# A change to a kernel

A Trainium2 kernel in raw Bass. Each change is traced through the code before it is run; then its result is given, and at the end why.

## The inputs

From the reference program:

~~~python
kernel_name = 'mk_audio_tower_d1_tok_audfeat768_r4_da238d'
~~~

The reference program's inputs, by name, type and shape:

~~~text
x: float32 [64, 256, 192]
L0_tok_W_w: float32 [192, 192]
L0_tok_W_b: float32 [192]
L0_tok_b: float32 [192]
L0_tok_V_w: float32 [1, 192]
L0_tok_V_b: float32 [1]
L0_tok_P_w: float32 [192, 192]
L0_tok_P_b: float32 [192]
L0_attn_basis_w: float32 [64, 192]
L0_attn_core: float32 [64, 64]
L0_attn_head_residual: float32 [12, 64, 64]
L0_attn_value_w: float32 [192, 192]
L0_attn_value_b: float32 [192]
L0_ffn_gate_weight: float32 [8, 192]
L0_ffn_gate_bias: float32 [8]
L0_ffn_w1: float32 [8, 128, 192]
L0_ffn_w2: float32 [8, 192, 128]
L0_ffn_w3: float32 [8, 128, 192]
L0_ffn_sw1: float32 [128, 192]
L0_ffn_sw2: float32 [192, 128]
L0_ffn_sw3: float32 [128, 192]
~~~

## The kernel

This version passes the check below. Parts that the changes do not touch are left out, as marked.

~~~python
import numpy as np
import concourse.bass as bass
from concourse import mybir
from contextlib import ExitStack
F32 = mybir.dt.float32
F16 = mybir.dt.float16
I32 = mybir.dt.int32
ALU = mybir.AluOpType
ACT = mybir.ActivationFunctionType
AX = mybir.AxisListType
B, S, D = 64, 256, 192
PL, STRIDE = 4, 2
P = (S - PL) // STRIDE + 1
NH, R = 12, 64
HD = D // NH
HV = HD + 1
U = 4
NU = NH // U
UW = U * P
E, TOPK, G = 8, 2, 4
I = 128
NE = E + 1
CUT = D + 1 - 128
# ... lines 24 to 28 left out
def on(n):
    return not isinstance(n, int) or 0 <= n < B
def later(n, k):
    return not isinstance(n, int) or n >= k
def it_first(it, first):
    return isinstance(it, int) and it == first
def walk(eng, step):
    for it in range(HEAD):
        step(it, it % 2)
    with eng.Fori(HEAD // 2, TAIL // 2) as pair:
        for odd in range(2):
            step(2 * pair + odd, odd)
    for it in range(TAIL, LAST):
        step(it, it % 2)
def windows(x):
    return bass.AP(tensor=x.tensor, offset=0, ap=[[S * D, B], [STRIDE * D, P], [1, PL * D]])
def audio_tower(nc, x, w_tok, b_tok, v_tok, vb_tok, p_tok, attn_w, attn_vb, core, head_res,
                gate_w, gate_b, w1, w3, w2, eye, shift, out):
    with ExitStack() as ctx:
# ... lines 48 to 58 left out
        value_b = sb("value_b", [128, D])
        gate_bias = sb("gate_bias", [128, E])
        eye_s = sb("eye_s", [128, 128])
        eye16 = sb("eye16", [128, 128], F16)
        shift_s = sb("shift_s", [128, 128])
        w2_s = sb("w2_s", [128, NE, D])
        AW = 128 + D
        attn_hi = sb("attn_hi", [128, 3, AW], F16)
        attn_lo = sb("attn_lo", [128, 2, AW], F16)
        gate_hi = sb("gate_hi", [128, 3, E], F16)
        gate_lo = sb("gate_lo", [128, 2, E], F16)
# ... lines 70 to 80 left out
        NSC = 6
        BASIS, VALUE, GATE, HEADS, W1, W3 = range(NSC)
        amax = sb("amax", [128, NSC])
        amax_all = sb("amax_all", [128, NSC])
        power = sb("power", [128, NSC])
# ... lines 86 to 93 left out
        wins = sb("wins", [P, 2, PL, D])
        xT = sb("xT", [128, 2, 4 * 128])
        th = sb("th", [128, 2, 2 * D])
        score = sb("score", [128, 2, 2])
        win_max = sb("win_max", [P, 1])
        win_d = sb("win_d", [P, PL])
        win_e = sb("win_e", [P, PL])
        win_z = sb("win_z", [P, 1])
        win_r = sb("win_r", [P, 1])
        win_w = sb("win_w", [P, 2, PL])
        half = sb("half", [P, 2, D])
        pooled = sb("pooled", [P, 2, D + 1])
        pooledT = sb("pooledT", [128, 2, 2 * P])
        res = sb("res", [P, B, D])
# ... lines 108 to 113 left out
        z1 = sb("z1", [P, 2, 2 * D], F16)
        z2 = sb("z2", [P, 2, 2 * D], F16)
        z1T = sb("z1T", [128, 2, 3, P], F16)
        z2T = sb("z2T", [128, B, 3, P], F16)
        lat_a = sb("lat_a", [128, 2, P], F16)
        lat_b = sb("lat_b", [128, 2, P], F16)
        vals = sb("vals", [P, 2, NH, HV])
# ... lines 121 to 125 left out
        max_hl = sb("max_hl", [P, 2, 2 * NH], F16)
        max_hlT = sb("max_hlT", [2 * NH, 2, P], F16)
        probs = sb("probs", [P, 2, UW])
        ctxT = sb("ctxT", [128, 2, NU * P])
        recip = sb("recip", [P, NH])
        att = sb("att", [P, 2, D])
        logits = sb("logits", [P, B, E])
# ... lines 133 to 135 left out
        tok_bank, pool_bank, lat_bank, turn_bank = (bank(n) for n in ("tok_b", "pool_b", "lat_b_", "turn_b"))
        q_bank, max_bank, s_bank, ctx_bank = (bank(n) for n in ("q_bank", "max_b", "s_bank", "ctx_b"))
        banks = [tok_bank, pool_bank, lat_bank, turn_bank, q_bank, max_bank, s_bank, ctx_bank]
        lat16 = lat_bank[:, :].bitcast(F16)
        turn16 = turn_bank[:, :].bitcast(F16)
        s = {n: sem(n) for n in (
# ... lines 142 to 149 left out
            "score_part", "score_done", "win_max_done", "win_d_done", "win_z_done", "win_r_done",
            "win_w_done", "stats1", "mv1", "xn1", "stats2", "mv2", "xn2", "z1T_copied", "lat_lo",
            "val_done", "q_lo", "max_done", "maxT_copied", "recip_done", "att_done", "logits_copied",
            "vpe1", "rstd1", "z1_hi", "z1_done", "vpe2", "rstd2", "z2_hi", "z2_done", "lat_b_done",
            "prod_done", "half_done", "pooled_done", "neg_done", "max_hi", "max_hl_done", "res_done",
# ... lines 155 to 159 left out
        def _(sp):
            for dst, src in ((w_tok_s[:], w_tok), (b_tok_s[96:128, :], b_tok), (v_tok_s[:], v_tok),
                             (vb_s[:], vb_tok), (p_tok_s[:], p_tok), (eye_s[:], eye), (shift_s[:], shift)):
                sp.dma_start(dst, src).then_inc(s["tok_params"], 16)
            for dst, src in ((attn_raw, attn_w), (value_b[:], attn_vb), (gate_raw[:], gate_w),
                             (gate_bias[:], gate_b)):
                sp.dma_start(dst, src).then_inc(s["attn_params"], 16)
            sp.dma_start(head_raw, head_res).then_inc(s["head_params"], 16)
# ... lines 168 to 189 stand in the diff
                if isinstance(it, int) and it == 3:
                    sp.wait_ge(s["ffn_ready"], 1)
                    sp.dma_start(stage[:], w3).then_inc(s["w3_params"], 16)
            walk(sp, step)
            with sp.Fori(0, NG) as g:
                sp.wait_ge(s["acc_done"], NE * (g + 1))
                sp.dma_start(out[bass.ts(g, TB), :, :].rearrange("b p d -> p b d"),
                             res[:, bass.ts(g, TB), :]).then_inc(s["stored"], 16)
            sp.wait_ge(s["stored"], 16 * NG)
        @block.gpsimd
        def _(pool):
            for m, (place, value) in enumerate((
                    (pairs[:, :, :, D:D + 1], 1.0), (pooled[:, :, D:D + 1], 1.0), (vals[:, :, :, HD:HV], 1.0),
                    (q_b[R:128, :, :], 0.0), (lat_b[R:128, :, :], 0.0), (lat_b[R:R + 2, :, :], SHIFT),
# ... lines 204 to 209 left out
            def norm_scale(n, k, mv_done, vpe_done, rstd_done):
                pool.wait_ge(mv_done, n + 1)
                pool.tensor_tensor(vpe[:, k, :], mv[:, k, 1:2], eps[0:P, :], ALU.add).then_inc(vpe_done, 1)
                pool.wait_ge(vpe_done, n + 1)
                pool.tensor_tensor(rstd[:, k, :], vpe[:, k, :], minus_half[0:P, :],
                                   ALU.pow).then_inc(rstd_done, 1)
            def split_norm(n, k, par, z, xn_done, hi_done, lo_done, readers):
                pool.wait_ge(xn_done, n + 1)
                if later(n, 2):
                    pool.wait_ge(readers, n - 1)
                pool.tensor_tensor(z[:, par, 0:D], xn[:, k, :], zero[0:P, :].to_broadcast([P, D]),
                                   ALU.add).then_inc(hi_done, 1)
                pool.wait_ge(hi_done, n + 1)
                pool.tensor_tensor(z[:, par, D:2 * D], xn[:, k, :], z[:, par, 0:D],
                                   ALU.subtract).then_inc(lo_done, 1)
# ... lines 225 to 233 stand in the diff
                                       ALU.mult).then_inc(s["neg_done"], 1)
                    pool.wait_ge(s["neg_done"], j + 1)
                    if later(j, 2):
                        pool.wait_ge(s["maxT_psum"], j - 1)
                    pool.tensor_tensor(max_hl[:, par, 0:NH], neg_max[:], zero[0:P, :].to_broadcast([P, NH]),
                                       ALU.add).then_inc(s["max_hi"], 1)
# ... lines 240 to 274 stand in the diff
                    pool.partition_all_reduce(amax_all[:, c:c + 1], amax[:, c:c + 1], 128,
                                              bass.bass_isa.ReduceOp.absmax).then_inc(s["amax_done"], 1)
            walk(pool, step)
        @block.scalar
        def _(act):
            def step(it, par):
                t, a, z, j, k, l = (it - m for m in range(1, 7))
                odd = 1 - par
                def query_hi(u):
                    if not on(j):
                        return
                    act.wait_ge(s["q_psum"], NU * j + u + 1)
                    act.activation(q_a[:, par, u * UW:(u + 1) * UW], q_bank[:, 0:UW],
                                   ACT.Copy).then_inc(s["q_hi"], 1)
                def exps(u):
                    if not on(k):
                        return
                    act.wait_ge(s["s_psum"], NU * k + u + 1)
                    if later(k, 1) or u >= 2:
# ... lines 294 to 344 stand in the diff
            def silus(n, half_):
                act.wait_ge(s["h1_psum"], n + 1)
                if not isinstance(n, int) or n >= 2:
                    act.wait_ge(s["inner_done"], n - 1)
                act.activation(silu[:, half_, :], banks[half_][:, 0:TB * P], ACT.Silu,
                               scale=power[:, W1:W1 + 1]).then_inc(s["silu_done"], 1)
# ... lines 351 to 356 left out
        def _(dve):
# ... lines 358 to 373 left out
            dve.tensor_tensor(w_tok_s[96:128, 1, :], w_tok_s[96:128, 1, :], b_tok_s[96:128, :],
                              ALU.add).then_inc(s["tok_ready"], 1)
# ... lines 376 to 386 left out
            biggest(HEADS, head_raw, AX.XY).then_inc(s["amax_part"], 1)
# ... lines 388 to 398 left out
            dve.tensor_scalar(gate_scale[:], power[:, GATE:GATE + 1], 0.5, None,
                              ALU.mult).then_inc(s["attn_ready"], 1)
            def prepare_ffn(c, params, hi, lo):
                dve.wait_ge(params, 16)
                raw = stage[:].rearrange("p (a n) -> p a n", a=3)
                biggest(c, raw[:, 0:2, :], AX.XY).then_inc(s["amax_part"], 1)
                dve.wait_ge(s["amax_done"], c - 2)
                scale_of(c, c + 1)
                for tile in range(3):
                    dve.tensor_scalar(hi[:, tile, :], raw[:, tile, :], inverse[:, c:c + 1], None,
                                      ALU.mult).then_inc(s["w_hi"], 1)
                    dve.wait_ge(s["w_hi"], 3 * (c - W1) + tile + 1)
                for tile in range(2):
                    last = dve.scalar_tensor_tensor(lo[:, tile, :], raw[:, tile, :], inverse[:, c:c + 1],
                                                    hi[:, tile, :], ALU.mult, ALU.subtract)
                last.then_inc(s["ffn_ready"], 1)
            def norm_stats(n, k, stats_done):
                dve.bn_stats(stats[:, k, :], res[:, n, :]).then_inc(stats_done, 1)
                dve.wait_ge(stats_done, n + 1)
                dve.memset(after_stats[:], 0.0)
            def norm_mean(k, mv_done):
                dve.bn_aggr(mv[:, k, :], stats[:, k, :]).then_inc(mv_done, 1)
            def normed(n, k, rstd_done, xn_done, split_done):
                dve.wait_ge(rstd_done, n + 1)
                if later(n, 1):
                    dve.wait_ge(split_done, n)
                dve.tensor_scalar(xn[:, k, :], res[:, n, :], mv[:, k, 0:1], rstd[:, k, :],
                                  ALU.subtract, ALU.mult).then_inc(xn_done, 1)
            def step(it, par):
                t, a, z, j, k, l = (it - m for m in range(1, 7))
                odd = 1 - par
                def query_lo(u):
                    if not on(j):
                        return
                    dve.wait_ge(s["q_hi"], NU * j + u + 1)
                    dve.tensor_tensor(q_b[0:R, par, u * UW:(u + 1) * UW], q_bank[0:R, 0:UW],
                                      q_a[0:R, par, u * UW:(u + 1) * UW], ALU.subtract).then_inc(s["q_lo"], 1)
                def maxima(u):
                    if not on(j):
                        return
                    dve.wait_ge(s["max_psum"], NU * j + u + 1)
                    if u == 0 and later(j, 2):
                        dve.wait_ge(s["neg_done"], j - 1)
# ... lines 442 to 453 stand in the diff
                        dve.wait_ge(s["win_psum"], t - 1)
                    for c in range(2):
                        dve.tensor_tensor_reduce(
                            out=th[:, odd, c * D:(c + 1) * D], in0=th[:, odd, c * D:(c + 1) * D], in1=v_tok_s[:], scale=1.0,
                            scalar=vb_s[:, 0:1], op0=ALU.mult, op1=ALU.add,
# ... lines 459 to 523 stand in the diff
                    prepare_ffn(W3, s["w3_params"], w3_hi, w3_lo)
            walk(dve, step)
            sizes = (("sig", E), ("biased", E), ("masked", E), ("rank", E), ("cmp", E),
                     ("group", G), ("group_rank", G), ("group_cmp", G), ("norm", 1))
            room, at = {}, 0
            for name, width in sizes:
                room[name] = stage[0:P, at:at + B * width].rearrange("p (b e) -> p b e", e=width)
                at += B * width
# ... lines 532 to 566 left out
            def inners(n, half_):
# ... lines 568 to 571 left out
                dve.scalar_tensor_tensor(inner[:, half_, :], banks[2 + half_][:, 0:TB * P], power[:, W3:W3 + 1],
                                         silu[:, half_, :], ALU.mult, ALU.mult).then_inc(s["inner_done"], 1)
# ... lines 574 to 600 left out
        def _(pe):
            def mm(out_, lhsT, rhs, start=True, stop=True):
                return pe.matmul(out_, lhsT, rhs, start=start, stop=stop)
            def split_product(out_, left, right):
                terms = [(0, 0), (1, 0), (2, 0), (0, 1), (1, 1)]
                for m, (tile, lo) in enumerate(terms):
                    last = mm(out_, left(tile, lo), right(tile, lo), start=(m == 0), stop=(m == len(terms) - 1))
                return last
            def norm_transposes(dst16, z, par):
                for c in range(3):
                    last = pe.transpose(dst16[:, c * 128:c * 128 + P], z[:, par, c * 128:(c + 1) * 128],
                                        eye16[0:P, 0:P])
                return last
            def step(it, par):
                t, a, z, j, k, l = (it - m for m in range(1, 7))
                odd = 1 - par
# ... lines 617 to 622 stand in the diff
                        o = q_bank[:, h * P:(h + 1) * P]
                        mm(o, head_hi[:, u * U + h, :], lat_a[:, par, :], stop=False)
                        last = mm(o, head_lo[:, u * U + h, :], lat_a[:, par, :], start=False)
                    last.then_inc(s["q_psum"], 1)
                def max_scores(u):
# ... lines 628 to 634 stand in the diff
                        last = mm(max_bank[0:P, h * P:(h + 1) * P], q_a[:, par, c:c + P], lat_a[:, par, :])
                    last.then_inc(s["max_psum"], 1)
                def scores(u):
                    if not on(k):
# ... lines 639 to 644 stand in the diff
                    cols = slice(u * UW, (u + 1) * UW)
                    mm(s_bank[0:P, 0:UW], lat_a[:, odd, :], q_a[:, odd, cols], stop=False)
                    mm(s_bank[0:P, 0:UW], lat_b[:, odd, :], q_b[:, odd, cols],
                       start=False).then_inc(s["s_psum"], 1)
                def weighted(u):
                    if not on(k):
                        return
                    pe.wait_ge(s["exp_done"], NU * k + u + 1)
                    if u == 0 and later(k, 1):
                        pe.wait_ge(s["ctxT_copied"], k)
                    for h in range(U):
                        last = pe.matmul(ctx_bank[32 * h:32 * h + HV, u * P:(u + 1) * P],
# ... lines 657 to 662 stand in the diff
                        pe.wait_ge(s["tok_ready"], 1)
                    pe.wait_ge(s["pairs_in"], 16 * (t + 1))
                    if later(t, 1):
                        pe.wait_ge(s["tanh_done"], t)
                    for c in range(2):
                        for tile, at in enumerate((0, CUT)):
# ... lines 669 to 675 stand in the diff
                        for tile in range(2):
                            o = (2 * c + tile) * 128
# ... lines 678 to 755 stand in the diff
                                ("ffn_ready", 2), ("w2_params", 16)):
                pe.wait_ge(s[name], count)
            def up(n, g, e, half_):
                z = z2T[:, bass.ts(g, TB), :, :]
                cols = slice(e * I, (e + 1) * I)
                for first, hi, lo, read, done in ((0, w1_hi, w1_lo, "silu_done", "h1_psum"),
# ... lines 762 to 764 left out
                    split_product(banks[first + half_][:, 0:TB * P],
                                  lambda tile, low: (lo if low else hi)[:, tile, cols],
                                  lambda tile, low: z[:, :, tile, :]).then_inc(s[done], 1)
            def down(n, e, half_):
# ... lines 769 to 771 left out
                for b in range(TB):
                    y = banks[4 + 2 * half_ + b // 2][0:P, (b % 2) * 256:(b % 2) * 256 + D]
                    last = mm(y, inner[:, half_, b * P:(b + 1) * P], w2_s[:, e, :])
                last.then_inc(s["y_psum"], 1)
# ... lines 776 to 821 left out
        "core": np.tile(v["L0_attn_core"], (2, 2)),
# ... lines 823 to 841 left out
~~~

## The check

Each version is built for the chip and then run in the instruction-level simulator with its race detector on. The run must end, and the outputs must be finite and agree with the reference within bounds. A version can fail by a data race, a semaphore race, a deadlock, NaN or inf, wrong values, a read of memory that it has not written, or a refusal by the build. The simulator fills memory that was never written with NaN and refuses most reads of bytes that still belong to an earlier tile. The race detector takes semaphore waits and drains, with what follows from them, as order. Queue order serves between TensorE's matmuls and transposes, except in the row-tile case below; on another engine it does not order a compute instruction's write after an earlier compute instruction's read, whatever the distance. It also counts as data races, when nothing orders them, two engines on one PSUM bank and 32-partition quadrant, reads included; two matmuls from different row tiles of one tiling mode into one bank and quadrant; and two Pool instructions in which different Q7 cores both read or both write the same 16 partitions, the cores being counted from each operand's start partition. A wait on an engine's compute instruction covers its earlier compute instructions. Most reads of SBUF or PSUM bytes last written under another tensor's name are refused, padding included.

## Change 1, to the kernel above

~~~diff
--- before.py
+++ after.py
@@ -168,22 +168,21 @@
             sp.dma_start(core_raw, core).then_inc(s["head_params"], 16)
             sp.dma_start(w2_s[:], w2).then_inc(s["w2_params"], 16)
             def step(it, par):
-                n = it
+                n, w, j = it, it - 1, it - 4
+                if on(w):
+                    if later(w, 1):
+                        sp.wait_ge(s["half_done"], w)
+                    sp.dma_start(wins[:, 1 - par, :, :].rearrange("p l d -> p (l d)"),
+                                 windows(x)[w, :, :]).then_inc(s["wins_in"], 16)
                 if on(n):
                     if later(n, 1):
                         sp.wait_ge(s["xT_psum"], n)
                     sp.dma_start(pairs[:, par, :, 0:D],
                                  x[n, :, :].rearrange("(q c) d -> q c d", c=2)).then_inc(s["pairs_in"], 16)
-                j = it - 4
                 if on(j):
                     sp.wait_ge(s["maxT_copied"], j + 1)
                     sp.dma_start(q_b[R:R + 2, par, :].rearrange("r (h n) -> r h n", h=NH),
                                  max_hlT[:, par, :]).then_inc(s["max_rows_in"], 16)
-                if on(n):
-                    if later(n, 1):
-                        sp.wait_ge(s["half_done"], n)
-                    sp.dma_start(wins[:, par, :, :].rearrange("p l d -> p (l d)"),
-                                 windows(x)[n, :, :]).then_inc(s["wins_in"], 16)
                 if isinstance(it, int) and it == 1:
                     sp.wait_ge(s["attn_ready"], 1)
                     sp.dma_start(stage[:], w1).then_inc(s["w1_params"], 16)
@@ -225,9 +224,28 @@
             def step(it, par):
                 t, a, z, j, k, l = (it - m for m in range(1, 7))
                 odd = 1 - par
+                if on(z):
+                    norm_scale(z, 0, s["mv1"], s["vpe1"], s["rstd1"])
                 if on(l):
-                    norm_scale(l, 1, s["mv2"], s["vpe2"], s["rstd2"])
                     split_norm(l, 1, par, z2, s["xn2"], s["z2_hi"], s["z2_done"], s["z2T_psum"])
+                if on(z):
+                    split_norm(z, 0, odd, z1, s["xn1"], s["z1_hi"], s["z1_done"], s["z1T_psum"])
+                if on(a):
+                    pool.wait_ge(s["win_w_done"], a + 1)
+                    pool.wait_ge(s["wins_in"], 16 * (a + 1))
+                    pool.tensor_tensor(wins[:, par, :, :], wins[:, par, :, :],
+                                       win_w[:, par, :].unsqueeze(2).to_broadcast([P, PL, D]),
+                                       ALU.mult).then_inc(s["prod_done"], 1)
+                    pool.wait_ge(s["prod_done"], a + 1)
+                    if later(a, 1):
+                        pool.wait_ge(s["pooled_done"], a)
+                    pool.tensor_tensor(half[:], wins[:, par, 0:2, :], wins[:, par, 2:4, :],
+                                       ALU.add).then_inc(s["half_done"], 1)
+                    pool.wait_ge(s["half_done"], a + 1)
+                    if later(a, 2):
+                        pool.wait_ge(s["pooledT_psum"], a - 1)
+                    pool.tensor_tensor(pooled[:, par, 0:D], half[:, 0, :], half[:, 1, :],
+                                       ALU.add).then_inc(s["pooled_done"], 1)
                 if on(j):
                     pool.wait_ge(s["max_done"], NU * (j + 1))
                     pool.tensor_tensor(neg_max[:], row_max[:, par, :], unshift[0:P, :].to_broadcast([P, NH]),
@@ -240,35 +258,17 @@
                     pool.wait_ge(s["max_hi"], j + 1)
                     pool.tensor_tensor(max_hl[:, par, NH:2 * NH], neg_max[:], max_hl[:, par, 0:NH],
                                        ALU.subtract).then_inc(s["max_hl_done"], 1)
-                if on(a):
-                    norm_scale(a, 0, s["mv1"], s["vpe1"], s["rstd1"])
-                    split_norm(a, 0, par, z1, s["xn1"], s["z1_hi"], s["z1_done"], s["z1T_psum"])
-                if on(k):
-                    pool.wait_ge(s["att_done"], k + 1)
-                    pool.tensor_tensor(res[:, k, :], res[:, k, :], att[:, odd, :],
-                                       ALU.add).then_inc(s["res_done"], 1)
                 if on(z):
                     pool.wait_ge(s["lat_hi"], z + 1)
                     if later(z, 2):
                         pool.wait_ge(s["s_psum"], NU * (z - 1))
                     pool.tensor_tensor(lat_b[0:R, odd, :], lat_a[0:R, odd, :], zero[0:R, :].to_broadcast([R, P]),
                                        ALU.add).then_inc(s["lat_b_done"], 1)
-                if on(t):
-                    pool.wait_ge(s["win_w_done"], t + 1)
-                    pool.wait_ge(s["wins_in"], 16 * (t + 1))
-                    pool.tensor_tensor(wins[:, odd, :, :], wins[:, odd, :, :],
-                                       win_w[:, odd, :].unsqueeze(2).to_broadcast([P, PL, D]),
-                                       ALU.mult).then_inc(s["prod_done"], 1)
-                    pool.wait_ge(s["prod_done"], t + 1)
-                    if later(t, 1):
-                        pool.wait_ge(s["pooled_done"], t)
-                    pool.tensor_tensor(half[:], wins[:, odd, 0:2, :], wins[:, odd, 2:4, :],
-                                       ALU.add).then_inc(s["half_done"], 1)
-                    pool.wait_ge(s["half_done"], t + 1)
-                    if later(t, 2):
-                        pool.wait_ge(s["pooledT_psum"], t - 1)
-                    pool.tensor_tensor(pooled[:, odd, 0:D], half[:, 0, :], half[:, 1, :],
-                                       ALU.add).then_inc(s["pooled_done"], 1)
+                if on(k):
+                    pool.wait_ge(s["att_done"], k + 1)
+                    pool.tensor_tensor(res[:, k, :], res[:, k, :], att[:, odd, :],
+                                       ALU.add).then_inc(s["res_done"], 1)
+                    norm_scale(k, 1, s["mv2"], s["vpe2"], s["rstd2"])
                 if isinstance(it, int) and it in (1, 3):
                     c = 4 + it // 2
                     pool.wait_ge(s["amax_part"], c - 2)
@@ -294,51 +294,63 @@
                         act.wait_ge(s["ctx_psum"], NU * k + u - 1)
                     act.activation(probs[:, (odd + u) % 2, :], s_bank[0:P, 0:UW], ACT.Exp,
                                    scale=exp_scale[0:P, :]).then_inc(s["exp_done"], 1)
+                query_hi(0)
+                if on(a):
+                    act.wait_ge(s["win_d_done"], a + 1)
+                    act.activation(win_e[:], win_d[:], ACT.Exp).then_inc(s["win_exp"], 1)
+                if it_first(it, 5):
+                    act.wait_ge(s["attn_ready"], 1)
+                exps(0)
+                query_hi(1)
+                exps(1)
+                if on(l):
+                    act.wait_ge(s["z2T_psum"], l + 1)
+                    act.activation(z2T[:, l, :, :], turn16[:, 0:384].rearrange("p (c n) -> p c n", c=3)[:, :, 0:P],
+                                   ACT.Copy).then_inc(s["z2T_copied"], 1)
+                query_hi(2)
+                if on(z):
+                    act.wait_ge(s["z1T_psum"], z + 1)
+                    act.activation(z1T[:, odd, :, :], lat16[:, 0:384].rearrange("p (c n) -> p c n", c=3)[:, :, 0:P],
+                                   ACT.Copy).then_inc(s["z1T_copied"], 1)
+                exps(2)
                 if on(t):
                     act.wait_ge(s["xT_psum"], t + 1)
                     if later(t, 2):
                         act.wait_ge(s["tok_psum"], t - 1)
                     act.activation(xT[:, odd, :], tok_bank[:, :], ACT.Copy).then_inc(s["xT_copied"], 1)
-                query_hi(0)
-                if on(t):
-                    act.wait_ge(s["tok_psum"], t + 1)
-                    if later(t, 2):
-                        act.wait_ge(s["score_done"], t - 1)
-                    act.activation(th[:, odd, :], tok_bank[:, 0:2 * D], ACT.Tanh).then_inc(s["tanh_done"], 1)
-                query_hi(1)
-                if it_first(it, 5):
-                    act.wait_ge(s["attn_ready"], 1)
-                exps(0)
-                if on(t):
-                    act.wait_ge(s["win_d_done"], t + 1)
-                    act.activation(win_e[:], win_d[:], ACT.Exp).then_inc(s["win_exp"], 1)
-                if on(l):
-                    act.wait_ge(s["z2T_psum"], l + 1)
-                    act.activation(z2T[:, l, :, :], turn16[:, 0:384].rearrange("p (c n) -> p c n", c=3)[:, :, 0:P],
-                                   ACT.Copy).then_inc(s["z2T_copied"], 1)
-                query_hi(2)
-                exps(1)
+                if on(z):
+                    act.wait_ge(s["lat_psum"], z + 1)
+                    if later(z, 2):
+                        act.wait_ge(s["s_psum"], NU * (z - 1))
+                    act.activation(lat_a[:, odd, :], lat_bank[:, 0:P], ACT.Copy).then_inc(s["lat_hi"], 1)
+                if on(k):
+                    act.wait_ge(s["ctx_psum"], NU * (k + 1))
+                    if later(k, 2):
+                        act.wait_ge(s["att_psum"], k - 1)
+                    act.activation(ctxT[:, odd, :], ctx_bank[:, 0:NU * P],
+                                   ACT.Copy).then_inc(s["ctxT_copied"], 1)
                 if on(a):
                     act.wait_ge(s["pooledT_psum"], a + 1)
                     if later(a, 2):
                         act.wait_ge(s["h_psum"], a - 1)
                     act.activation(pooledT[:, par, :], pool_bank[:, 0:2 * P],
                                    ACT.Copy).then_inc(s["pooledT_copied"], 1)
-                exps(2)
+                if on(l):
+                    act.wait_ge(s["logit_psum"], l + 1)
+                    act.activation(logits[:, l, :], turn_bank[0:P, 0:E], ACT.Copy).then_inc(s["logits_copied"], 1)
+                if on(j):
+                    act.wait_ge(s["maxT_psum"], j + 1)
+                    if later(j, 2):
+                        act.wait_ge(s["max_rows_in"], 16 * (j - 1))
+                    act.activation(max_hlT[:, par, :], lat16[0:2 * NH, 0:P], ACT.Copy).then_inc(s["maxT_copied"], 1)
+                if on(t):
+                    act.wait_ge(s["tok_psum"], t + 1)
+                    if later(t, 2):
+                        act.wait_ge(s["score_done"], t - 1)
+                    act.activation(th[:, odd, :], tok_bank[:, 0:2 * D], ACT.Tanh).then_inc(s["tanh_done"], 1)
                 if on(a):
                     act.wait_ge(s["h_psum"], a + 1)
                     act.activation(res[:, a, :], pool_bank[0:P, 0:D], ACT.Copy).then_inc(s["h_copied"], 1)
-                if on(k):
-                    act.wait_ge(s["ctx_psum"], NU * (k + 1))
-                    if later(k, 2):
-                        act.wait_ge(s["att_psum"], k - 1)
-                    act.activation(ctxT[:, odd, :], ctx_bank[:, 0:NU * P],
-                                   ACT.Copy).then_inc(s["ctxT_copied"], 1)
-                if on(z):
-                    act.wait_ge(s["lat_psum"], z + 1)
-                    if later(z, 2):
-                        act.wait_ge(s["s_psum"], NU * (z - 1))
-                    act.activation(lat_a[:, odd, :], lat_bank[:, 0:P], ACT.Copy).then_inc(s["lat_hi"], 1)
             walk(act, step)
             act.wait_ge(s["logits_copied"], B)
             act.activation(logits[:], logits[:], ACT.Tanh, scale=gate_scale[0:P, :]).then_inc(s["gate_tanh"], 1)
@@ -442,12 +454,57 @@
                     dve.tensor_reduce(row_max[:, par, u * U:(u + 1) * U],
                                       max_bank[0:P, 0:UW].rearrange("p (h m) -> p h m", h=U),
                                       AX.X, ALU.max).then_inc(s["max_done"], 1)
+                if on(z):
+                    dve.wait_ge(s["h_copied"], z + 1)
+                    norm_stats(z, 0, s["stats1"])
+                    norm_mean(0, s["mv1"])
                 if on(l):
-                    dve.wait_ge(s["res_done"], l + 1)
-                    norm_stats(l, 1, s["stats2"])
+                    normed(l, 1, s["rstd2"], s["xn2"], s["z2_done"])
+                if on(a):
+                    dve.wait_ge(s["win_psum"], a + 1)
+                    dve.tensor_reduce(win_max[:], pool_bank[0:P, 0:PL], AX.X, ALU.max).then_inc(s["win_max_done"], 1)
+                    dve.wait_ge(s["win_max_done"], a + 1)
+                    dve.tensor_scalar(win_d[:], pool_bank[0:P, 0:PL], win_max[:], None,
+                                      ALU.subtract).then_inc(s["win_d_done"], 1)
+                query_lo(0)
+                if on(z):
+                    normed(z, 0, s["rstd1"], s["xn1"], s["z1_done"])
+                if on(a):
+                    dve.wait_ge(s["win_exp"], a + 1)
+                    dve.tensor_reduce(win_z[:], win_e[:], AX.X, ALU.add).then_inc(s["win_z_done"], 1)
+                    dve.wait_ge(s["win_z_done"], a + 1)
+                    dve.reciprocal(win_r[:], win_z[:]).then_inc(s["win_r_done"], 1)
+                    dve.wait_ge(s["win_r_done"], a + 1)
+                    if later(a, 2):
+                        dve.wait_ge(s["prod_done"], a - 1)
+                    dve.tensor_scalar(win_w[:, par, :], win_e[:], win_r[:], None,
+                                      ALU.mult).then_inc(s["win_w_done"], 1)
+                maxima(0)
+                for u in range(1, NU):
+                    query_lo(u)
+                    maxima(u)
+                if on(z):
+                    dve.wait_ge(s["lat_hi"], z + 1)
+                    dve.tensor_tensor(lat_a[R:128, odd, :], lat_bank[R:128, 0:P], lat_a[R:128, odd, :],
+                                      ALU.subtract).then_inc(s["lat_lo"], 1)
+                    dve.wait_ge(s["val_psum"], z + 1)
+                    dve.scalar_tensor_tensor(
+                        vals[:, odd, :, 0:HD], max_bank[0:P, 0:D].rearrange("p (h d) -> p h d", d=HD),
+                        power[0:P, VALUE:VALUE + 1], value_b[0:P, :].rearrange("p (h d) -> p h d", d=HD),
+                        ALU.mult, ALU.add).then_inc(s["val_done"], 1)
+                if on(k):
+                    dve.wait_ge(s["att_psum"], k + 1)
+                    att_ps = turn_bank[0:P, 0:NU * 128].rearrange("p (h d) -> p h d", d=32)
+                    dve.reciprocal(recip[:], att_ps[:, :, HD]).then_inc(s["recip_done"], 1)
+                    dve.wait_ge(s["recip_done"], k + 1)
+                    if later(k, 2):
+                        dve.wait_ge(s["res_done"], k - 1)
+                    dve.tensor_tensor(att[:, odd, :].rearrange("p (h d) -> p h d", d=HD), att_ps[:, :, 0:HD],
+                                      recip[:].unsqueeze(2).to_broadcast([P, NH, HD]),
+                                      ALU.mult).then_inc(s["att_done"], 1)
+                    dve.wait_ge(s["res_done"], k + 1)
+                    norm_stats(k, 1, s["stats2"])
                     norm_mean(1, s["mv2"])
-                    normed(l, 1, s["rstd2"], s["xn2"], s["z2_done"])
-                query_lo(0)
                 if on(t):
                     dve.wait_ge(s["tanh_done"], t + 1)
                     if later(t, 2):
@@ -459,65 +516,6 @@
                             accum_out=score[:, odd, c:c + 1]).then_inc(s["score_part" if c == 0 else "score_done"], 1)
                         if c == 0:
                             dve.wait_ge(s["score_part"], t + 1)
-                maxima(0)
-                query_lo(1)
-                if on(t):
-                    dve.wait_ge(s["win_psum"], t + 1)
-                    dve.tensor_reduce(win_max[:], pool_bank[0:P, 0:PL], AX.X, ALU.max).then_inc(s["win_max_done"], 1)
-                    dve.wait_ge(s["win_max_done"], t + 1)
-                    dve.tensor_scalar(win_d[:], pool_bank[0:P, 0:PL], win_max[:], None,
-                                      ALU.subtract).then_inc(s["win_d_done"], 1)
-                maxima(1)
-                if on(t):
-                    dve.wait_ge(s["win_exp"], t + 1)
-                    dve.tensor_reduce(win_z[:], win_e[:], AX.X, ALU.add).then_inc(s["win_z_done"], 1)
-                    dve.wait_ge(s["win_z_done"], t + 1)
-                    dve.reciprocal(win_r[:], win_z[:]).then_inc(s["win_r_done"], 1)
-                    dve.wait_ge(s["win_r_done"], t + 1)
-                    if later(t, 2):
-                        dve.wait_ge(s["prod_done"], t - 1)
-                    dve.tensor_scalar(win_w[:, odd, :], win_e[:], win_r[:], None,
-                                      ALU.mult).then_inc(s["win_w_done"], 1)
-                query_lo(2)
-                maxima(2)
-                if on(l):
-                    dve.wait_ge(s["logit_psum"], l + 1)
-                    dve.tensor_copy(logits[:, l, :], turn_bank[0:P, 0:E]).then_inc(s["logits_copied"], 1)
-                if on(a):
-                    dve.wait_ge(s["h_copied"], a + 1)
-                    norm_stats(a, 0, s["stats1"])
-                    norm_mean(0, s["mv1"])
-                if on(j):
-                    dve.wait_ge(s["maxT_psum"], j + 1)
-                    if later(j, 2):
-                        dve.wait_ge(s["max_rows_in"], 16 * (j - 1))
-                    dve.tensor_copy(max_hlT[:, par, :], turn16[0:2 * NH, 0:P]).then_inc(s["maxT_copied"], 1)
-                if on(z):
-                    dve.wait_ge(s["z1T_psum"], z + 1)
-                    dve.tensor_copy(z1T[:, odd, :, :],
-                                    lat16[:, 0:384].rearrange("p (c n) -> p c n", c=3)[:, :, 0:P]
-                                    ).then_inc(s["z1T_copied"], 1)
-                if on(a):
-                    normed(a, 0, s["rstd1"], s["xn1"], s["z1_done"])
-                if on(k):
-                    dve.wait_ge(s["att_psum"], k + 1)
-                    att_ps = turn_bank[0:P, 0:NU * 128].rearrange("p (h d) -> p h d", d=32)
-                    dve.reciprocal(recip[:], att_ps[:, :, HD]).then_inc(s["recip_done"], 1)
-                    dve.wait_ge(s["recip_done"], k + 1)
-                    if later(k, 2):
-                        dve.wait_ge(s["res_done"], k - 1)
-                    dve.tensor_tensor(att[:, odd, :].rearrange("p (h d) -> p h d", d=HD), att_ps[:, :, 0:HD],
-                                      recip[:].unsqueeze(2).to_broadcast([P, NH, HD]),
-                                      ALU.mult).then_inc(s["att_done"], 1)
-                if on(z):
-                    dve.wait_ge(s["lat_hi"], z + 1)
-                    dve.tensor_tensor(lat_a[R:128, odd, :], lat_bank[R:128, 0:P], lat_a[R:128, odd, :],
-                                      ALU.subtract).then_inc(s["lat_lo"], 1)
-                    dve.wait_ge(s["val_psum"], z + 1)
-                    dve.scalar_tensor_tensor(
-                        vals[:, odd, :, 0:HD], lat_bank[0:P, 128:128 + D].rearrange("p (h d) -> p h d", d=HD),
-                        power[0:P, VALUE:VALUE + 1], value_b[0:P, :].rearrange("p (h d) -> p h d", d=HD),
-                        ALU.mult, ALU.add).then_inc(s["val_done"], 1)
                 if isinstance(it, int) and it == 1:
                     prepare_ffn(W1, s["w1_params"], w1_hi, w1_lo)
                 if isinstance(it, int) and it == 3:
@@ -617,6 +615,8 @@
                 def queries(u):
                     if not on(j):
                         return
+                    if u == 0:
+                        pe.wait_ge(s["lat_lo"], j + 1)
                     if later(j, 1) or u:
                         pe.wait_ge(s["q_lo"], NU * j + u)
                     for h in range(U):
@@ -628,7 +628,9 @@
                     if not on(j):
                         return
                     pe.wait_ge(s["q_hi"], NU * j + u + 1)
-                    if later(j, 1) or u:
+                    if u == 0:
+                        pe.wait_ge(s["val_done"], j + 1)
+                    else:
                         pe.wait_ge(s["max_done"], NU * j + u)
                     for h in range(U):
                         c = (u * U + h) * P
@@ -639,6 +641,7 @@
                         return
                     if u == 0:
                         pe.wait_ge(s["max_rows_in"], 16 * (k + 1))
+                        pe.wait_ge(s["lat_b_done"], k + 1)
                         pe.wait_ge(s["q_lo"], NU * (k + 1))
                     if later(k, 1) or u:
                         pe.wait_ge(s["exp_done"], NU * k + u)
@@ -657,6 +660,34 @@
                                          vals[:, odd, u * U + h, :], probs[:, (odd + u) % 2, h * P:(h + 1) * P],
                                          start=True, stop=True, tile_position=(0, 32 * h))
                     last.then_inc(s["ctx_psum"], 1)
+                queries(0)
+                if on(a):
+                    pe.wait_ge(s["score_done"], a + 1)
+                    if later(a, 1):
+                        pe.wait_ge(s["h_copied"], a)
+                    mm(pool_bank[0:P, 0:2], eye_s[:, 0:P], score[:, par, :])
+                    mm(pool_bank[0:P, 2:4], shift_s[:, 0:P], score[:, par, :]).then_inc(s["win_psum"], 1)
+                scores(0)
+                max_scores(0)
+                queries(1)
+                weighted(0)
+                scores(1)
+                max_scores(1)
+                if on(l):
+                    pe.wait_ge(s["z2_done"], l + 1)
+                    pe.wait_ge(s["att_done"], l + 1)
+                    norm_transposes(turn16, z2, par).then_inc(s["z2T_psum"], 1)
+                queries(2)
+                if on(z):
+                    pe.wait_ge(s["z1_done"], z + 1)
+                    if on(j - 1):
+                        pe.wait_ge(s["maxT_copied"], j)
+                    elif later(z, 1):
+                        pe.wait_ge(s["lat_lo"], z)
+                    norm_transposes(lat16, z1, odd).then_inc(s["z1T_psum"], 1)
+                weighted(1)
+                scores(2)
+                max_scores(2)
                 if on(t):
                     if it_first(it, 1):
                         pe.wait_ge(s["consts"], 10)
@@ -669,7 +700,45 @@
                             o = (2 * c + tile) * 128
                             last = pe.transpose(tok_bank[:, o:o + 128], pairs[:, odd, c, at:at + 128], eye_s[:])
                     last.then_inc(s["xT_psum"], 1)
-                queries(0)
+                weighted(2)
+                if on(l):
+                    pe.wait_ge(s["z2T_copied"], l + 1)
+                    split_product(turn_bank[0:P, 0:E], lambda tile, lo: z2T[:, l, tile, :],
+                                  lambda tile, lo: (gate_lo if lo else gate_hi)[:, tile, :]
+                                  ).then_inc(s["logit_psum"], 1)
+                if on(z):
+                    if it_first(it, 3):
+                        pe.wait_ge(s["attn_ready"], 1)
+                    pe.wait_ge(s["z1T_copied"], z + 1)
+                    split_product(lat_bank[:, 0:P], lambda tile, lo: (attn_lo if lo else attn_hi)[:, tile, 0:128],
+                                  lambda tile, lo: z1T[:, odd, tile, :]).then_inc(s["lat_psum"], 1)
+                    if on(j):
+                        pe.wait_ge(s["max_done"], NU * (j + 1))
+                    split_product(max_bank[0:P, 0:D], lambda tile, lo: z1T[:, odd, tile, :],
+                                  lambda tile, lo: (attn_lo if lo else attn_hi)[:, tile, 128:AW]
+                                  ).then_inc(s["val_psum"], 1)
+                if on(a):
+                    pe.wait_ge(s["pooled_done"], a + 1)
+                    pe.wait_ge(s["win_d_done"], a + 1)
+                    for tile, at in enumerate((0, CUT)):
+                        last = pe.transpose(pool_bank[:, tile * P:(tile + 1) * P], pooled[:, par, at:at + 128],
+                                            eye_s[0:P, 0:P])
+                    last.then_inc(s["pooledT_psum"], 1)
+                if on(j):
+                    pe.wait_ge(s["max_hl_done"], j + 1)
+                    if on(z):
+                        pe.wait_ge(s["lat_lo"], z + 1)
+                    else:
+                        pe.wait_ge(s["maxT_copied"], j)
+                    pe.transpose(lat16[0:2 * NH, 0:P], max_hl[:, par, :], eye16[0:P, 0:P]).then_inc(s["maxT_psum"], 1)
+                if on(k):
+                    pe.wait_ge(s["ctxT_copied"], k + 1)
+                    if on(l):
+                        pe.wait_ge(s["logits_copied"], l + 1)
+                    for u in range(NU):
+                        last = pe.transpose(turn_bank[0:P, u * 128:(u + 1) * 128], ctxT[:, odd, u * P:(u + 1) * P],
+                                            eye_s[:])
+                    last.then_inc(s["att_psum"], 1)
                 if on(t):
                     pe.wait_ge(s["xT_copied"], t + 1)
                     for c in range(2):
@@ -678,78 +747,12 @@
                             last = mm(tok_bank[:, c * D:(c + 1) * D], xT[:, odd, o:o + 128], w_tok_s[:, tile, :],
                                       start=(tile == 0), stop=(tile == 1))
                     last.then_inc(s["tok_psum"], 1)
-                max_scores(0)
-                queries(1)
-                scores(0)
-                if on(t):
-                    pe.wait_ge(s["score_done"], t + 1)
-                    if later(t, 2):
-                        pe.wait_ge(s["h_copied"], t - 1)
-                    mm(pool_bank[0:P, 0:2], eye_s[:, 0:P], score[:, odd, :])
-                    mm(pool_bank[0:P, 2:4], shift_s[:, 0:P], score[:, odd, :]).then_inc(s["win_psum"], 1)
-                max_scores(1)
-                if on(l):
-                    pe.wait_ge(s["z2_done"], l + 1)
-                    pe.wait_ge(s["att_done"], l + 1)
-                    norm_transposes(turn16, z2, par).then_inc(s["z2T_psum"], 1)
-                queries(2)
-                scores(1)
-                weighted(0)
-                max_scores(2)
-                if on(a):
-                    pe.wait_ge(s["pooled_done"], a + 1)
-                    if on(t):
-                        pe.wait_ge(s["win_d_done"], t + 1)
-                    for tile, at in enumerate((0, CUT)):
-                        last = pe.transpose(pool_bank[:, tile * P:(tile + 1) * P], pooled[:, par, at:at + 128],
-                                            eye_s[0:P, 0:P])
-                    last.then_inc(s["pooledT_psum"], 1)
-                if on(l):
-                    pe.wait_ge(s["z2T_copied"], l + 1)
-                    split_product(turn_bank[0:P, 0:E], lambda tile, lo: z2T[:, l, tile, :],
-                                  lambda tile, lo: (gate_lo if lo else gate_hi)[:, tile, :]
-                                  ).then_inc(s["logit_psum"], 1)
-                scores(2)
-                weighted(1)
                 if on(a):
                     pe.wait_ge(s["pooledT_copied"], a + 1)
                     for tile in range(2):
                         last = mm(pool_bank[0:P, 0:D], pooledT[:, par, tile * P:(tile + 1) * P], p_tok_s[:, tile, :],
                                   start=(tile == 0), stop=(tile == 1))
                     last.then_inc(s["h_psum"], 1)
-                if on(j):
-                    pe.wait_ge(s["max_hl_done"], j + 1)
-                    if on(l):
-                        pe.wait_ge(s["logits_copied"], l + 1)
-                    elif later(j, 1):
-                        pe.wait_ge(s["att_done" if on(k - 1) else "maxT_copied"], k if on(k - 1) else j)
-                    pe.transpose(turn16[0:2 * NH, 0:P], max_hl[:, par, :], eye16[0:P, 0:P]).then_inc(s["maxT_psum"], 1)
-                weighted(2)
-                if on(z):
-                    pe.wait_ge(s["z1_done"], z + 1)
-                    if later(z, 1):
-                        pe.wait_ge(s["val_done"], z)
-                    norm_transposes(lat16, z1, odd).then_inc(s["z1T_psum"], 1)
-                if on(k):
-                    pe.wait_ge(s["ctxT_copied"], k + 1)
-                    if on(j):
-                        pe.wait_ge(s["maxT_copied"], j + 1)
-                    elif on(l):
-                        pe.wait_ge(s["logits_copied"], l + 1)
-                    for u in range(NU):
-                        last = pe.transpose(turn_bank[0:P, u * 128:(u + 1) * 128], ctxT[:, odd, u * P:(u + 1) * P],
-                                            eye_s[:])
-                    last.then_inc(s["att_psum"], 1)
-                if on(z):
-                    if it_first(it, 3):
-                        pe.wait_ge(s["attn_ready"], 1)
-                    pe.wait_ge(s["z1T_copied"], z + 1)
-                    split_product(lat_bank[:, 0:P], lambda tile, lo: (attn_lo if lo else attn_hi)[:, tile, 0:128],
-                                  lambda tile, lo: z1T[:, odd, tile, :]).then_inc(s["lat_psum"], 1)
-                    pe.wait_ge(s["lat_lo"], z + 1)
-                    split_product(lat_bank[0:P, 128:128 + D], lambda tile, lo: z1T[:, odd, tile, :],
-                                  lambda tile, lo: (attn_lo if lo else attn_hi)[:, tile, 128:AW]
-                                  ).then_inc(s["val_psum"], 1)
             walk(pe, step)
             for name, count in (("tanh_done", B), ("h_copied", B), ("val_done", B), ("logits_copied", B),
                                 ("q_lo", NU * B), ("max_done", NU * B), ("exp_done", NU * B), ("ctxT_copied", B),
~~~

### Trace

1. Hunks in order.
   - SP loads `wins` for w = it-1 into slot `1 - par`, first in the step.
   - Pool moves the window product, `half` and `pooled` from t to a, norm 1 from a to z, and the norm 2 scale to k after `res_done`.
   - ACT is reordered. It takes over the `logits`, `max_hlT` and `z1T` copies, and the window exp moves to a.
   - DVE is reordered: window softmax at a, norm 1 at z, stats 2 at k, the score at the end. `vals` now reads `max_bank`.
   - PE gains waits on `lat_lo`, `val_done` and `lat_b_done`. The val product goes to `max_bank`, and maxT goes to `lat16` instead of `turn16`.

2. Parities. At it = 8: t=7, a=6, z=5, j=4, k=3, l=2, so a, j, l use `par` = 0 and t, z, k use `odd` = 1. `score[:, par]`, `win_w[:, par]`, `pooled[:, par]`, `z1` at `odd` and `wins[:, 1 - par]` for w=7 all match their item.

3. SP. Could `wins` w=7 overwrite item 5, or its count mix with another load? `half_done` >= 7 means items 0..6 are consumed, so no earlier load is in flight. At it=1, w=0 goes to slot 0 with no wait. At it=64, w=63 is still on. The consumer at a waits `16 * (a + 1)`, issued one step earlier. `pairs` waits `xT_psum` as before. The `max_rows_in` DMA for j is issued after `maxT_copied`, which follows ACT's exps. Those follow PE scores that waited for the preceding DMA's 16, so the counts do not mix.

4. `pool_bank`. PE writes columns 0:4 after `score_done` a+1 and `h_copied` a. DVE reads them twice, and the transposes wait `pooled_done` a+1 and `win_d_done` a+1. ACT copies, h waits `pooledT_copied`, and ACT reads h. Only one engine is in the bank at a time. At it=2 there is no earlier h, and `later(a, 1)` is false, correctly.

5. Window scratch. `win_max` for a follows `win_psum`, hence `h_copied` a and the previous `win_d_done`. `win_e` is rewritten after `win_d_done` a+1, a later DVE instruction than the last `win_w`, and a wait on it covers the earlier ones. `win_w` waits `prod_done` a-1. `half` waits `pooled_done` a, and `pooled` waits `pooledT_psum` a-1. All close.

6. `lat_bank`. Does maxT collide with the latent readers? The sequence at it=8 is:
   - z1 transposes wait `maxT_copied` 4 (item 3 copied).
   - ACT copies, then the lat product waits `z1T_copied`.
   - ACT makes `lat_hi`, and DVE `lat_lo` waits on it.
   - maxT waits `lat_lo` z+1, and ACT copies.

   At it=4, j-1=-1 takes the branch `lat_lo` >= 1. At it=5, `maxT_copied` >= 1 is item 0. At it=67 z is off, and the else branch waits 63, the count at which item 62 is copied. No pair is left unordered.

7. `max_bank`. Val z waits `max_done` NU*(j+1). At it=3 j is off and the bank is fresh. `max_scores(0)` of the next step waits `val_done` j+1, the same item. That replaces the old `max_done` wait, which the val product had already met. At it=67, `val_done` >= 64 is reached at it=66. The 192 columns fit a bank. `scalar_tensor_tensor` has one PSUM tensor input, and the other is `value_b` at partition 0.

8. `vals[:, odd]` for z shares its slot with k, still read by `weighted`. DVE waits `val_psum` z+1, issued after `weighted(2)`. The Trainium skill's TensorE page says matmuls complete in program order, so the reads are finished. `lat_a[:, odd]` waits `s_psum` NU*(z-1) = NU*(k+1), which covers k's scores. `z1T[:, odd]` follows `z1T_psum`, after the products of z-2.

9. `turn_bank`. z2 transposes wait `att_done` l+1; logits wait `z2T_copied`; att transposes wait `logits_copied` l+1. At it=5 l is off and the bank is unused. ACT and DVE readers alternate through PE.

10. Norm state. Is `mv[:, 1]` overwritten before `normed(l)` reads it? `normed(l)` comes early in the step, and `norm_mean(1)` for k follows the wait on DVE's own `stats2`, which covers it. Pool writes `rstd[:, 1]` after `mv2` k+1, later than that reader. For set 0, `stats1` z+1 covers `normed(z-1)`, and `rstd1` covers Pool's reads of `mv` and `vpe`. `xn` waits `z1_done` z or `z2_done` l.

11. Deadlock, early part of a middle step. DVE starts with `h_copied` z+1 from the previous step, and Pool scales. `normed(l)` needs the previous step's `rstd2`. PE runs queries(0), windows, scores(0) and max_scores(0) on earlier-step data plus `q_hi`. DVE does `win_d` and query_lo(0), and ACT exp gives `win_exp`. Pool's `split_norm(z)` needs `normed(z)`, which sits before `win_z`, so z1 and pooled proceed. queries(2) needs query_lo(1), after maxima(0), whose matmuls are already issued.

12. Deadlock, late part. lat needs `z1T_copied`; val needs maxima(2), whose matmuls precede it. Then `lat_lo`, pooledT, maxT, and att after ACT's pooledT and logits copies. The ACT order pooledT, logits, maxT has each producer earlier on PE. DVE's `res_done` k+1 wait needs Pool past lat_b, which needs only `lat_hi`. tok does not need DVE's score, and h comes last. No cycle.

13. Head steps. At it=1, DVE's `prepare_ffn` needs w1, which SP issues after `xT_psum` 1. At it=3, SP first needs `half_done` 2, which Pool's a=1 supplies in that step, then `xT_psum` 3. ACT waits `attn_ready` before the first exps at it=5. PE's `consts` wait at it=1 precedes the window matmuls of it=2.

14. Epilogue. FFN writes banks 2 and 3. Is the last `maxT_copied` covered? Scores of k=63 waited `max_rows_in` 1024, which SP issued after `maxT_copied` 64. The last att read is covered by `att_done` 64 and the logits by `logits_copied` B. The moved ACT copies read PSUM, which ScalarE may do in any dtype, and write SBUF. Lines left out set `HEAD`, `TAIL` and `LAST`; printed uses agree with 8, 64 and 70.

15. Forecast: no fault found. The riskiest new access is the val product in `max_bank`, closed by `max_done` NU*(j+1) before it and `val_done` j+1 in `max_scores(0)` after it. Next is maxT in `lat16`, closed by `lat_lo` z+1 and `maxT_copied` j. A pass is expected.

Verdict before the run: it passes the check (chance of passing: 88 in 100).

### Result

The version passed the check.

## Why change 1 passed

A near version failed with a data race:

~~~text
RaceCondition: Single-core race (core 0)
READ(lat_a) without proper synchronization with prior op WRITE(lat_a) which is DVE instruction #58, but this READ is only synchronized with DVE instructions through #57.
Prior Instruction I-1408 : DVE TensorTensor wait:S[lat_hi]>=1 out=[dt.float16@lat_a_set+16256:[[254, 64], [1, 127]]] in=[dt.float32@lat_b__set+32768:[[512, 64], [1, 127]], dt.float16@lat_a_set+16256:[[254, 64], [1, 127]]] op=AluOpType.subtract  update:S[lat_lo]++1
[cut]
~~~

From that version to this one:

~~~diff
--- before.py
+++ after.py
@@ -616,4 +616,6 @@
                     if not on(j):
                         return
+                    if u == 0:
+                        pe.wait_ge(s["lat_lo"], j + 1)
                     if later(j, 1) or u:
                         pe.wait_ge(s["q_lo"], NU * j + u)
@@ -640,4 +642,5 @@
                     if u == 0:
                         pe.wait_ge(s["max_rows_in"], 16 * (k + 1))
+                        pe.wait_ge(s["lat_b_done"], k + 1)
                         pe.wait_ge(s["q_lo"], NU * (k + 1))
                     if later(k, 1) or u:
~~~

The easiest place to break was item 0 of `lat_a`. DVE writes rows `R:128` and increments `lat_lo`, and `queries(0)` reads all of `lat_a[:, par, :]`. The earlier kernel ordered this through `pe.wait_ge(s["lat_lo"], z + 1)` before the value product in `lat_bank`. Moving that product to `max_bank` removed the wait. The new `lat_lo` wait before the maxT transpose sits under `if on(j)`. At it=3, z=0 and j=-1, so PE skips it. At it=4, `queries(0)` for j=0 runs before that step's other `lat_lo` waits and before `val_done` in `max_scores(0)`. For item 1, the maxT wait at it=4 already asks for `lat_lo` 2, so only the first item is open.

The near version's message fits. The unordered write is the DVE subtract with `wait:S[lat_hi]>=1`, which is item 0, and the read is ordered only through #57. The message does not print the reader; it is likely a `queries(0)` matmul. The passing version adds `pe.wait_ge(s["lat_lo"], j + 1)` at u == 0, which asks for 1 at it=4.

The deciding rule comes from the check and the message: a read on another engine needs a wait that reaches the write. The Trainium skill's overview likewise says engines synchronize only through semaphores. A chip run of the near version was not run.

The trace in hindsight. The forecast was right, but no step tested the read of `lat_a` in `queries(0)` after the `lat_lo` write. Step 1 only lists the new wait. Step 6 follows `lat_lo` for the bank, and step 8 checks only the overwrite of `lat_a`. So the decisive ordering for item 0 was never closed.

Step 12 is false in "which needs only `lat_hi`": the code also has `pool.wait_ge(s["s_psum"], NU * (z - 1))`, which is 12 at it=8 with NU=3. PE has issued those scores earlier in the step, so the absence of a cycle stands.

Step 14 guessed `HEAD`, `TAIL` and `LAST`, whose lines are left out. The pass settles, in the simulator, the bank handovers and the deadlock doubts of steps 4 to 13.

To carry over. When a product moves to another PSUM bank and its wait goes with it, check which SBUF reads that wait also ordered, and test the first pipeline trip, where a replacement wait under another stage's `on()` guard is skipped.
